# A change to a kernel

A Trainium2 kernel in raw Bass. Each change is traced through the code before it is run; then its result is given, and at the end why.

## The inputs

From the reference program:

~~~python
kernel_name = 'mk_gnn_preln_d1_gnn_r8_7c8c53'
_drawn_inputs = setup_inputs
def setup_inputs(seed: int=0):
    np.random.seed(seed)
    _w = jnp.asarray
    def _rec_inputs():
        import jax
        import jax.numpy as jnp
        _gk = jax.random.key(seed)
        x = -0.0005121 + 1.001 * jax.random.normal(jax.random.fold_in(_gk, 1), (6250, 64), jnp.float32)
        src = jax.random.randint(jax.random.fold_in(_gk, 2), (200000,), 0, 6250, jnp.int32)
        dst = jnp.minimum((6250 * jax.random.uniform(jax.random.fold_in(_gk, 3), (200000,)) ** 2.0).astype(jnp.int32), 49999)
        _o = jnp.argsort(dst, stable=True)
        src = src[_o]
        dst = dst[_o]
        edge_attr_64 = 0.000189758 + 1.00013 * jax.random.normal(jax.random.fold_in(_gk, 12), (200000, 64), jnp.float32)
        return (x, src, dst, edge_attr_64)
    x, src, dst, edge_attr_64 = _rec_inputs()
    def _L0_gnn_setup():
        import jax, jax.numpy as jnp
        import numpy as np
        N_NODES = 6250
        N_EDGES = 100000
        D_NODE = 64
        HID = 64
        N_TGT = 64
        def _init_linear(key, fan_in, fan_out):
            kw, kb = jax.random.split(key)
            bound = 1.0 / np.sqrt(fan_in)
            W = jax.random.uniform(kw, (fan_in, fan_out), minval=-bound, maxval=bound, dtype=jnp.float32)
            b = jax.random.uniform(kb, (fan_out,), minval=-bound, maxval=bound, dtype=jnp.float32)
            return (W, b)
        key = jax.random.key(seed)
        ks = jax.random.split(key, 8)
        x = jax.random.normal(ks[0], (N_NODES, D_NODE), dtype=jnp.float32)
        edge_index = jax.random.randint(ks[1], (2, N_EDGES), 0, N_NODES, dtype=jnp.int64)
        edge_attr = jax.random.normal(ks[2], (N_EDGES, HID), dtype=jnp.float32)
        u = jax.random.normal(ks[3], (1, 16), dtype=jnp.float32)
        batch = jnp.zeros((N_NODES,), dtype=jnp.int64)
        W1a, b1a = _init_linear(ks[4], D_NODE + HID, HID)
        W1b, b1b = _init_linear(ks[5], HID, HID)
        W2a, b2a = _init_linear(ks[6], D_NODE + HID, HID)
        W2b, b2b = _init_linear(ks[7], HID, N_TGT)
        return {'x': x, 'edge_index': edge_index, 'edge_attr': edge_attr, 'u': u, 'batch': batch, 'W1a': W1a, 'b1a': b1a, 'W1b': W1b, 'b1b': b1b, 'W2a': W2a, 'b2a': b2a, 'W2b': W2b, 'b2b': b2b}
    _L0_gnn_all = _L0_gnn_setup()
    _L0_gnn_in = {k: v for k, v in _L0_gnn_all.items() if k in ('u', 'W1a', 'b1a', 'W1b', 'b1b', 'W2a', 'b2a', 'W2b', 'b2b')}
    del _L0_gnn_all
    return {'x': x, 'src': src, 'dst': dst, 'edge_attr_64': edge_attr_64, 'L0_gnn_u': _L0_gnn_in['u'], 'L0_gnn_W1a': _L0_gnn_in['W1a'], 'L0_gnn_b1a': _L0_gnn_in['b1a'], 'L0_gnn_W1b': _L0_gnn_in['W1b'], 'L0_gnn_b1b': _L0_gnn_in['b1b'], 'L0_gnn_W2a': _L0_gnn_in['W2a'], 'L0_gnn_b2a': _L0_gnn_in['b2a'], 'L0_gnn_W2b': _L0_gnn_in['W2b'], 'L0_gnn_b2b': _L0_gnn_in['b2b']}
def setup_inputs(seed=0):
    import zlib
    import numpy as np
    out = dict(_drawn_inputs(seed))
    spreads = {}
    factors = {'edge_attr_64': 8.0,
     'L0_gnn_W1a': 6.748,
     'L0_gnn_b1a': 8.0,
     'L0_gnn_W1b': 2.915,
     'L0_gnn_b1b': 5.064,
     'L0_gnn_b2a': 5.473}
    for name, (base, spread) in spreads.items():
        noise = np.random.default_rng([zlib.crc32(name.encode()), seed]).standard_normal(out[name].shape)
        drawn = base * np.exp(spread * noise) if base else spread * noise
        out[name] = jnp.asarray(drawn.astype(out[name].dtype))
    for name, factor in factors.items():
        out[name] = (out[name] * factor).astype(out[name].dtype)
    return out
~~~

## The kernel

This version passes the check below. Parts that the changes do not touch are left out, as marked.

~~~python
import concourse.bass as bass
from concourse import mybir
from contextlib import ExitStack
N_NODES, D, N_EDGES = 6250, 64, 200000
# ... lines 5 to 18 stand in the diff
NODES = NT * P
# ... lines 20 to 43 stand in the diff
        def pb(name, shape, dt=f32):
            return ctx.enter_context(nc.psum_tensor(name, shape, dt))
        def sem(name):
            return ctx.enter_context(nc.semaphore(name))
        p_table = nc.dram_tensor("p_table", [NODES, D], f32).ap()
        digits = nc.dram_tensor("digits", [4, EDGES], bf16).ap()
        bases = nc.dram_tensor("bases", [1, ALL], i32).ap()
        sums = [nc.dram_tensor(f"sums{k}", [NODES, W], f32).ap() for k in range(TABLES)]
        ident = sb("ident", [P, P])
        upto = sb("upto", [P, P])
        spread = sb("spread", [4, 2, P], bf16)
        wts = sb("wts", [P, WCOLS])
# ... lines 56 to 61 stand in the diff
        xc = sb("xc", [P, NT, D])
        stat = sb("stat", [P, 3, NT])
# ... lines 64 to 93 stand in the diff
        gidx = sb("gidx", [P, RING, TPG], i32)
        grow = sb("grow", [P, RING, TPG, D])
        same = sb("same", [P, 2, TPG, P])
# ... lines 97 to 100 left out
        vv = sb("vv", [P, RING, TPG, W])
        srcs_ps = [pb(f"srcs_ps{b}", [P, 512]) for b in range(2)]
        dsts_ps = [pb(f"dsts_ps{b}", [P, 512]) for b in range(2)]
        z_ps = [pb(f"z_ps{b}", [P, 512]) for b in range(2)]
        c_ps = [pb(f"c_ps{b}", [P, 512]) for b in range(2)]
        (x_in, w_in, src_in, dst_in, rows_in0, rows_in1, digits_out, bases_out, base_in, base_row_in, ptab_out,
# ... lines 107 to 117 stand in the diff
            sem(n) for n in ("h_ready", "ht_raw", "ht_ready", "ht_kept", "p_raw", "p_ready"))
        et_in, wp_in, dig_in, gathered = ([sem(f"{n}{s}") for s in range(RING)] for n in ("et_in", "wp_in", "dig_in", "gathered"))
        scattered = [sem(f"scattered{k}") for k in range(TABLES)]
        ids_ready, onehot_ready, same_ready, z_ready, zsum_ready, gidx_ready, relu_ready, comb_ready, rows_ready, groups_ended, rank_ready = (
            sem(n) for n in ("ids_ready", "onehot_ready", "same_ready", "z_ready", "zsum_ready", "gidx_ready", "relu_ready",
# ... lines 123 to 159 stand in the diff
                    for s in range(RING):
                        g = i * RING + s
                        sp.wait_ge(z_ready, done(g + 1))
                        load(s, g + RING)
                        sp.dma_start(et[0:D, s, :], e_t[:, bass.ds((g + RING) * GE, GE)]).then_inc(et_in[s], 16)
# ... lines 165 to 180 stand in the diff
                nc.gpsimd.memset(upto[:], 1.0).then_inc(consts_ready, 1)
                nc.gpsimd.iota(trash_i[:], pattern=[[0, 1]], base=TRASH, channel_multiplier=1).then_inc(consts_ready, 1)
                nc.gpsimd.iota(wlane_i[:], pattern=[[0, 1]], base=1 - D, channel_multiplier=1).then_inc(consts_ready, 1)
                nc.gpsimd.memset(spread[:], 0.0).then_inc(consts_ready, 1)
                pool.wait_ge(consts_ready, 5)
                nc.gpsimd.affine_select(out=ident[:], in_=ident[:], compare_op=ALU.not_equal, fill=1.0, base=0,
# ... lines 187 to 207 stand in the diff
                            out=grow[:, slot, k, :], out_offset=None, in_=p_table[:, :],
                            in_offset=bass.IndirectOffsetOnAxis(ap=gidx[:, slot, k:k + 1], axis=0),
# ... lines 210 to 220 stand in the diff
                            out_offset=bass.IndirectOffsetOnAxis(ap=sidx[:, slot, k:k + 1], axis=0),
# ... lines 222 to 296 stand in the diff
                    main(z_ready)
                with act.Else():
                    main(zsum_ready)
                def mlp(b, m):
                    act.wait_ge(at_raw, done(m + 1))
                    act.wait_ge(hid_raw, done(m - 1))
                    nc.scalar.activation(at_st[:, b, :], srcs_ps[b][0:W, :], ACT.Copy).then_inc(at_ready, 1)
                    act.wait_ge(hid_raw, done(m + 1))
                    act.wait_ge(res_raw, done(m - 1))
                    nc.scalar.activation(hid_st[0:D, b, :], z_ps[b][0:D, :], ACT.Relu).then_inc(hid_ready, 1)
                turns_of_two(act, mlp)
            @block.vector
            def _(dve):
                steps = [0]
                def step(ins):
# ... lines 312 to 324 stand in the diff
                mean = stat[:, 0, :].rearrange("p (t a) -> p t a", a=1).to_broadcast([P, NT, D])
                step(nc.vector.tensor_tensor(xc[:], xs[:], mean, ALU.subtract))
                step(nc.vector.tensor_tensor(sq, xc[:], xc[:], ALU.mult))
                nc.vector.tensor_reduce(stat[:, 1, :], sq, AX.X, ALU.add).then_inc(var_ready, 1)
                dve.wait_ge(std_ready, 1)
                step(nc.vector.reciprocal(stat[:, 0, :], stat[:, 2, :]))
                def norm(b, m):
# ... lines 332 to 363 stand in the diff
                step(nc.vector.tensor_scalar(basew[:], basew[:], 1.0, None, ALU.subtract))
                def compare(slot, g):
                    b = slot % 2
                    dve.wait_ge(ids_ready, done(g + 1))
                    dve.wait_ge(z_ready, done(g - RING + 1))
                    nc.vector.tensor_scalar(et[D:P, slot, :], dsts_ps[b][D:P, :], basew[D:P, bass.ds(g, 1)], None,
                                            ALU.is_equal).then_inc(onehot_ready, 1)
                    dve.wait_ge(comb_ready, done(g - 1))
                    for k in range(TPG):
                        ins = nc.vector.scalar_tensor_tensor(
# ... lines 374 to 377 left out
                    dve.wait_ge(rank_ready, (g * 2 + 1) + START)
                    nc.vector.scalar_tensor_tensor(out=pick[:, b, :], in0=rank[:, b, :], scalar=1.0,
                                                   in1=src_t[:, bass.ds(g * TPG, TPG)], op0=ALU.is_equal,
                                                   op1=ALU.mult).then_inc(rank_ready, 1)
                    dve.wait_ge(rank_ready, (g * 2 + 2) + START)
                    dve.wait_ge(groups_ended, done(g - RING + 1))
                    nc.vector.tensor_scalar(sidx[:, slot, :], pick[:, b, :], trash[:, 0:1], None, ALU.add).then_inc(same_ready, 1)
                def add(slot, turn, g):
                    b = slot % 2
# ... lines 387 to 417 stand in the diff
                    nc.vector.tensor_tensor(a_st[:, b, :, :], total[:, bass.ds(m * TPG, TPG), :], rcount, ALU.mult).then_inc(a_ready, 1)
                def result(b, m):
                    dve.wait_ge(res_raw, done(m + 1))
# ... lines 421 to 448 stand in the diff
                    t.then_inc(ht_raw, 1)
                def p_rows(b, m):
                    pe.wait_ge(ht_ready, done(m + 1))
                    pe.wait_ge(p_ready, done(m - 1))
                    for k in range(TPG):
# ... lines 454 to 475 stand in the diff
                    pe.wait_ge(same_ready, done(g - 1))
                    nc.tensor.matmul(dsts_ps[b][:], spread[:, 1, :], dig[:, slot, :], start=True, stop=True)
                    nc.tensor.matmul(srcs_ps[b][:], spread[:, 0, :], dig[:, slot, :], start=True, stop=True).then_inc(ids_ready, 1)
                def z(slot, turn, g):
                    b = slot % 2
                    pe.wait_ge(et_in[slot], (turn + 1) * 16)
                    pe.wait_ge(wp_in[slot], (turn + 1) * 16)
                    pe.wait_ge(relu_ready, done(g - 1))
                    pe.wait_ge(onehot_ready, done(g + 1))
                    for k in range(TPG):
                        t = nc.tensor.matmul(z_ps[b][:, k * D:(k + 1) * D], et[:, slot, k * P:(k + 1) * P], wp[:, slot, :],
                                             start=True, stop=True)
                    t.then_inc(z_ready, 1)
                def combine(slot, g):
                    b = slot % 2
                    pe.wait_ge(same_ready, done(g + 1))
                    pe.wait_ge(relu_ready, done(g + 1))
                    pe.wait_ge(rows_ready, done(g - 1))
                    for k in range(TPG):
                        t = nc.tensor.matmul(c_ps[b][:, k * W:(k + 1) * W], same[:, b, k, :], rr[:, b, k, :],
                                             start=True, stop=True)
# ... lines 497 to 512 stand in the diff
                    pe.sem_inc(pe_past, 1)
                    for k in range(TPG):
                        t = nc.tensor.transpose(srcs_ps[b][0:W, k * P:(k + 1) * P], a_st[:, b, k, :], ident[:])
                    t.then_inc(at_raw, 1)
                def mlp(b, m):
# ... lines 518 to 521 left out
                    nc.tensor.matmul(z_ps[b][0:D, :], wc[:], at_st[:, b, :], start=False, stop=True).then_inc(hid_raw, 1)
                    pe.wait_ge(hid_ready, done(m + 1))
                    pe.wait_ge(res_ready, done(m - 1))
                    for k in range(TPG):
# ... lines 526 to 532 stand in the diff
    import concourse.bacc as bacc
    from concourse.bass_utils import run_bass_kernel_spmd
    more = EDGES - N_EDGES
    e_t = np.pad(np.asarray(edge_attr_64), ((0, more), (0, 0))).T
    src_p = np.pad(np.asarray(src), (0, more), constant_values=PAD_NODE)
# ... lines 538 to 550 stand in the diff
    nc = bacc.Bacc("TRN2", target_bir_lowering=False, num_devices=1)
    args = [nc.dram_tensor(n, a.shape, mybir.dt.from_np(a.dtype), kind="ExternalInput").ap() for n, a in arrays.items()]
# ... lines 553 to 556 left out
~~~

## The check

Each version is built for the chip and then run in the instruction-level simulator with its race detector on. The run must end, and the outputs must be finite and agree with the reference within bounds. A version can fail by a data race, a semaphore race, a deadlock, NaN or inf, wrong values, a read of memory that it has not written, or a refusal by the build. The simulator fills memory that was never written with NaN and refuses most reads of bytes that still belong to an earlier tile. The race detector takes semaphore waits and drains, with what follows from them, as order. Queue order serves between TensorE's matmuls and transposes, except in the row-tile case below; on another engine it does not order a compute instruction's write after an earlier compute instruction's read, whatever the distance. It also counts as data races, when nothing orders them, two engines on one PSUM bank and 32-partition quadrant, reads included; two matmuls from different row tiles of one tiling mode into one bank and quadrant; and two Pool instructions in which different Q7 cores both read or both write the same 16 partitions, the cores being counted from each operand's start partition. A wait on an engine's compute instruction covers its earlier compute instructions. Most reads of SBUF or PSUM bytes last written under another tensor's name are refused, padding included.

## Change 1, to the kernel above

~~~diff
--- before.py
+++ after.py
@@ -5,14 +5,15 @@
 P = 128
 TPG = 4
 GE = P * TPG
-RING = 4
-TURNS = -(-N_EDGES // (GE * RING))
-GROUPS = TURNS * RING
-EXTRA = 8
-ALL = GROUPS + EXTRA
+RING = 6
+GROUPS = -(-N_EDGES // GE)
+TURNS = GROUPS // RING
+LEFT = GROUPS % RING
+ROWG = 4
+ROWP = -(-(GROUPS + RING) // ROWG)
+ALL = ROWP * ROWG
 EDGES = ALL * GE
 COLS = EDGES // P
-ROWP = ALL // RING
 NT = -(-N_NODES // P)
 NT += -NT % TPG
 NTURNS = NT // TPG
@@ -20,24 +21,25 @@
 W = D + 1
 PAD_NODE = N_NODES
 TRASH = N_NODES + 1
-REUSE = 1
-TABLES = TPG * REUSE
+TABLES = 6
+LAG = -(-TABLES // TPG)
 WIN = P - D
 START = RING + 1
 EPS = 1e-5
 C_W1A_TOP = 0
 C_W1A_BOT = C_W1A_TOP + D
-C_W1B_T = C_W1A_BOT + RING * D
+C_W1B_T = C_W1A_BOT + D
 C_W2A_TOP = C_W1B_T + W
 C_W2A_BOT = C_W2A_TOP + D
 C_W2B = C_W2A_BOT + D
 WCOLS = C_W2B + D
+CHUNKS = [(0, 1)] + [(m, m + 4) for m in range(1, NTURNS, 4)]
 def done(n):
     return n + START
 def gnn_kernel(nc, x, e_t, src_col, dst_col, src_row, dst_row, weights, out):
     f32, i32, bf16 = mybir.dt.float32, mybir.dt.int32, mybir.dt.bfloat16
     ALU, ACT, AX = mybir.AluOpType, mybir.ActivationFunctionType, mybir.AxisListType
-    assert TRASH + P <= NODES
+    assert TRASH + P <= NODES and RING * TPG % TABLES == 0 and RING % 2 == 0 and NTURNS % 4 == 1
     with ExitStack() as ctx:
         def sb(name, shape, dt=f32):
             return ctx.enter_context(nc.sbuf_tensor(name, shape, dt))
@@ -56,6 +58,7 @@
         wc = sb("wc", [W, D])
         trash_i = sb("trash_i", [P, 1], i32)
         trash = sb("trash", [P, 1])
+        untrash = sb("untrash", [P, 1])
         epsb = sb("epsb", [P, 1])
         ones = sb("ones", [ROWP, P])
         xs = sb("xs", [P, NT, D])
@@ -64,30 +67,27 @@
         h_st = sb("h_st", [P, 2, TPG, D])
         ht_st = sb("ht_st", [W, 2, GE])
         ht = sb("ht", [W, NODES])
-        tab = [sb(f"tab{k}", [P, NT * W]) for k in range(4)]
+        tab = [sb(f"tab{k}", [P, NT * W]) for k in range(TABLES)]
         a_st = sb("a_st", [P, 2, TPG, W])
         at_st = sb("at_st", [W, 2, GE])
-        hid_st = sb("hid_st", [W, 2, GE])
-        sq = tab[1][:, 0:NT * D].rearrange("p (t d) -> p t d", d=D)
+        hid_st = ht_st
+        sq = tab[5][:, 0:NT * D].rearrange("p (t d) -> p t d", d=D)
         srcf = sb("srcf", [P, COLS])
         src_t = sb("src_t", [P, COLS])
-        dsti = sb("dsti", [P, COLS], i32)
+        dsti = tab[5][:, 0:COLS].bitcast(i32)
         basew = sb("basew", [P, ALL])
         base_i = sb("base_i", [P, ALL], i32)
         wlane_i = sb("wlane_i", [P, 1], i32)
         wlane = sb("wlane", [P, 1])
-        glow = sb("glow", [ROWP, 2, RING])
-        glow_i = sb("glow_i", [ROWP, RING], i32)
-        wide = sb("wide", [ROWP, RING])
+        glow = sb("glow", [ROWP, 2, ROWG])
+        glow_i = sb("glow_i", [ROWP, ROWG], i32)
+        wide = sb("wide", [ROWP, ROWG])
         wides = sb("wides", [ROWP, 1])
         fits = sb("fits", [P, 1])
         fits_i = sb("fits_i", [P, 1], i32)
         ids_i = src_t[:].bitcast(i32)
-        row_i = [sb(f"row_i{r}", [ROWP, RING * GE], i32) for r in range(2)]
-        dig_i = tab[3][0:ROWP, 0:RING * GE].bitcast(i32)
-        dig_j = tab[2][0:ROWP, 0:RING * GE].bitcast(i32)
-        dig_b = sb("dig_b", [ROWP, 4, RING * GE], bf16)
-        dstf = tab[1][0:ROWP, 0:RING * GE]
+        row_i = [tab[1 + r][0:ROWP, 0:ROWG * GE].bitcast(i32) for r in range(2)]
+        row_d = [tab[3 + r][0:ROWP, 0:ROWG * GE].bitcast(bf16).rearrange("p (d c) -> p d c", d=2) for r in range(2)]
         et = sb("et", [P, RING, GE])
         wp = sb("wp", [P, RING, D])
         dig = sb("dig", [4, RING, GE], bf16)
@@ -107,11 +107,13 @@
          res_out) = (
             sem(n) for n in ("x_in", "w_in", "src_in", "dst_in", "rows_in0", "rows_in1", "digits_out", "bases_out",
                              "base_in", "base_row_in", "ptab_out", "res_out"))
-        sums_in = [sem(f"sums_in{k}") for k in range(TABLES)]
+        sums_in = [sem(f"sums_in{c}") for c in range(len(CHUNKS))]
         rows_in = [rows_in0, rows_in1]
-        zeros_ready, consts_ready, ones_ready, digits_ready, bases_ready, wides_ready, fits_raw, flag_ready, wc_raw, wc_ready = (
-            sem(n) for n in ("zeros_ready", "consts_ready", "ones_ready", "digits_ready", "bases_ready", "wides_ready",
+        hi_ready, lo_ready = ([sem(f"{n}{r}") for r in range(2)] for n in ("hi_ready", "lo_ready"))
+        zeros_ready, consts_ready, ones_ready, src_ready, bases_ready, wides_ready, fits_raw, flag_ready, wc_raw, wc_ready = (
+            sem(n) for n in ("zeros_ready", "consts_ready", "ones_ready", "src_ready", "bases_ready", "wides_ready",
                              "fits_raw", "flag_ready", "wc_raw", "wc_ready"))
+        pool_sum, ht_ones = sem("pool_sum"), sem("ht_ones")
         dve_step, var_ready, std_ready, pool_past, pe_past = (
             sem(n) for n in ("dve_step", "var_ready", "std_ready", "pool_past", "pe_past"))
         h_ready, ht_raw, ht_ready, ht_kept, p_raw, p_ready = (
@@ -123,37 +125,55 @@
                              "comb_ready", "rows_ready", "groups_ended", "rank_ready"))
         total_ready, a_ready, at_raw, at_ready, hid_raw, hid_ready, res_raw, res_ready = (
             sem(n) for n in ("total_ready", "a_ready", "at_raw", "at_ready", "hid_raw", "hid_ready", "res_raw", "res_ready"))
+        def ended(t):
+            return 16 * (1 + len(range(t, GROUPS * TPG, TABLES)))
+        def main_loop(eng, step):
+            with eng.Fori(0, TURNS) as i:
+                for s in range(RING):
+                    step(s, i, i * RING + s)
+            for s in range(LEFT):
+                step(s, TURNS, TURNS * RING + s)
         def turns_of_two(eng, turn):
             with eng.Fori(0, NTURNS // 2) as i:
                 for b in range(2):
                     turn(b, i * 2 + b)
             if NTURNS % 2:
                 turn(0, NTURNS - 1)
+        def one_ahead(eng, first, second):
+            first(0, 0)
+            with eng.Fori(0, NTURNS // 2) as i:
+                for b in range(2):
+                    first(1 - b, i * 2 + b + 1)
+                    second(b, i * 2 + b)
+            second(0, NTURNS - 1)
         with nc.Block() as block:
             @block.sync
             def _(sp):
+                sp.dma_start(row_i[0], dst_row).then_inc(rows_in[0], 16)
                 sp.dma_start(xs[:], x.rearrange("(p t) d -> p t d", t=NT)).then_inc(x_in, 16)
-                for r, row in enumerate((dst_row, src_row)):
-                    sp.dma_start(row_i[r][:], row).then_inc(rows_in[r], 16)
+                sp.dma_start(row_i[1], src_row).then_inc(rows_in[1], 16)
                 sp.dma_start(wts[:], weights).then_inc(w_in, 16)
-                sp.dma_start(dsti[:], dst_col).then_inc(dst_in, 16)
                 for s in range(RING):
                     sp.dma_start(et[0:D, s, :], e_t[:, s * GE:(s + 1) * GE]).then_inc(et_in[s], 16)
                 sp.wait_ge(bases_ready, 1)
-                sp.dma_start(bases.rearrange("a (p r) -> (a p) r", r=RING), glow_i[:]).then_inc(bases_out, 16)
-                sp.wait_ge(digits_ready, 2)
-                sp.dma_start(digits[2:4].rearrange("r (p c) -> p r c", p=ROWP), dig_b[:, 2:4, :]).then_inc(digits_out, 16)
-                sp.wait_ge(digits_ready, 4)
-                sp.dma_start(digits[0:2].rearrange("r (p c) -> p r c", p=ROWP), dig_b[:, 0:2, :]).then_inc(digits_out, 16)
+                sp.dma_start(bases.rearrange("a (p r) -> (a p) r", r=ROWG), glow_i[:]).then_inc(bases_out, 16)
                 sp.wait_ge(bases_out, 16)
                 sp.dma_start(base_i[:], bases.to_broadcast([P, ALL])).then_inc(base_in, 16)
+                table, half = p_table.rearrange("(p t) d -> p t d", t=NT), NTURNS // 2
+                for m, n in ((0, half), (half, NTURNS)):
+                    sp.wait_ge(p_ready, done(n))
+                    sp.dma_start(table[:, m * TPG:n * TPG, :], xc[:, m * TPG:n * TPG, :]).then_inc(ptab_out, 16)
+                for r, at in enumerate((2, 0)):
+                    sp.wait_ge(hi_ready[r], 1)
+                    sp.wait_ge(lo_ready[r], 1)
+                    sp.dma_start(digits[at:at + 2].rearrange("d (p c) -> p d c", p=ROWP), row_d[r]).then_inc(digits_out, 16)
                 sp.wait_ge(base_in, 16)
                 sp.wait_ge(digits_out, 32)
+                sp.wait_ge(ptab_out, 32)
                 def load(slot, g):
                     base = sp.value_load(base_i[0:1, bass.ds(g, 1)], min_val=0, max_val=N_NODES - 1)
                     sp.dma_start(dig[:, slot, :], digits[:, bass.ds(g * GE, GE)]).then_inc(dig_in[slot], 16)
                     sp.dma_start(wp[D:P, slot, :], p_table[bass.ds(base, WIN), :]).then_inc(wp_in[slot], 16)
-                sp.wait_ge(ptab_out, 16)
                 for s in range(RING):
                     load(s, s)
                 with sp.Fori(0, TURNS) as i:
@@ -165,16 +185,23 @@
                 for s in range(RING):
                     for ring in (et_in, wp_in, dig_in):
                         sp.wait_ge(ring[s], 16 * (TURNS + 1))
-                for k in range(TABLES):
-                    sp.wait_ge(scattered[k], 16 * (GROUPS // REUSE + 1))
-                    sp.dma_start(tab[k][:], sums[k].rearrange("(p t) w -> p (t w)", t=NT)).then_inc(sums_in[k], 16)
-                sp.wait_ge(res_ready, done(NTURNS))
+                sp.wait_ge(relu_ready, done(GROUPS + 1))
+                for t in range(TABLES):
+                    sp.wait_ge(scattered[t], ended(t))
+                for c, (m, n) in enumerate(CHUNKS):
+                    for t in range(TABLES):
+                        sp.dma_start(tab[t][:, m * TPG * W:n * TPG * W],
+                                     sums[t].rearrange("(p t) w -> p (t w)", t=NT)[:, m * TPG * W:n * TPG * W]
+                                     ).then_inc(sums_in[c], 16)
                 full = N_NODES // NT
                 rest = N_NODES - full * NT
-                sp.dma_start(out[0:full * NT, :].rearrange("(p t) d -> p t d", t=NT), xc[0:full, :, :]).then_inc(res_out, 16)
+                rows = out[0:full * NT, :].rearrange("(p t) d -> p t d", t=NT)
+                for m, n in ((0, CHUNKS[-1][0]), CHUNKS[-1]):
+                    sp.wait_ge(res_ready, done(n))
+                    sp.dma_start(rows[:, m * TPG:n * TPG, :], xc[0:full, m * TPG:n * TPG, :]).then_inc(res_out, 16)
                 sp.dma_start(out[full * NT:, :].rearrange("(p t) d -> p t d", t=rest),
                              xc[full:full + 1, 0:rest, :]).then_inc(res_out, 16)
-                sp.wait_ge(res_out, 32)
+                sp.wait_ge(res_out, 48)
             @block.gpsimd
             def _(pool):
                 nc.gpsimd.memset(ident[:], 0.0).then_inc(consts_ready, 1)
@@ -187,21 +214,22 @@
                                         pattern=[[-1, P]], channel_multiplier=1).then_inc(consts_ready, 1)
                 nc.gpsimd.affine_select(out=upto[:], in_=upto[:], compare_op=ALU.is_ge, fill=0.0, base=0,
                                         pattern=[[-1, P]], channel_multiplier=1).then_inc(consts_ready, 1)
-                nc.gpsimd.affine_select(out=spread[:], in_=spread[:], compare_op=ALU.not_equal, fill=float(P), base=0,
+                nc.gpsimd.affine_select(out=spread[:], in_=spread[:], compare_op=ALU.not_equal, fill=1.0, base=0,
                                         pattern=[[-2, 2], [0, P]], channel_multiplier=1).then_inc(consts_ready, 1)
                 pool.wait_ge(consts_ready, 8)
                 nc.gpsimd.affine_select(out=spread[:], in_=spread[:], compare_op=ALU.not_equal, fill=1.0, base=-1,
                                         pattern=[[-2, 2], [0, P]], channel_multiplier=1).then_inc(consts_ready, 1)
+                nc.gpsimd.tensor_copy(trash[:], trash_i[:]).then_inc(consts_ready, 1)
+                nc.gpsimd.tensor_copy(wlane[:], wlane_i[:]).then_inc(consts_ready, 1)
+                pool.wait_ge(consts_ready, 11)
+                nc.gpsimd.tensor_scalar(untrash[:], trash[:], -1.0, None, ALU.mult).then_inc(consts_ready, 1)
                 nc.gpsimd.memset(tab[0][:], 0.0).then_inc(zeros_ready, 1)
                 pool.wait_ge(zeros_ready, 1)
+                pool.wait_ge(x_in, 16)
                 for k in range(TABLES):
                     pool.dma_start(sums[k].rearrange("(p t) w -> p (t w)", t=NT), tab[0][:]).then_inc(scattered[k], 16)
-                pool.sem_inc(ht_kept, START)
-                def keep(b, m):
-                    pool.wait_ge(ht_ready, done(m + 1))
-                    nc.gpsimd.tensor_copy(ht[:, bass.ds(m * GE, GE)], ht_st[:, b, :]).then_inc(ht_kept, 1)
-                pool.wait_ge(ones_ready, 5)
-                turns_of_two(pool, keep)
+                pool.wait_ge(consts_ready, 12)
+                nc.gpsimd.memset(ht[D:W, :], 1.0).then_inc(ht_ones, 1)
                 def gather(slot):
                     for k in range(TPG):
                         nc.gpsimd.indirect_dma_start(
@@ -210,11 +238,11 @@
                         ).then_inc(gathered[slot], 16)
                 def scatter(slot, turn, g):
                     for k in range(TPG):
-                        t = (slot % REUSE) * TPG + k
+                        before, t = divmod(slot * TPG + k, TABLES)
                         if k == 0:
                             pool.wait_ge(same_ready, done(g + 1))
                             pool.wait_ge(rows_ready, done(g + 1))
-                        pool.wait_ge(scattered[t], (turn * (RING // REUSE) + slot // REUSE + 1) * 16)
+                        pool.wait_ge(scattered[t], (turn * (RING * TPG // TABLES) + before + 1) * 16)
                         pool.sem_inc(pool_past, 1)
                         nc.gpsimd.indirect_dma_start(
                             out=sums[t][:, :],
@@ -222,75 +250,77 @@
                             in_=vv[:, slot, k, :], in_offset=None, compute_op=ALU.add,
                         ).then_inc(scattered[t], 16)
                     pool.sem_inc(groups_ended, 1)
-                pool.sem_inc(groups_ended, START - REUSE)
+                pool.sem_inc(groups_ended, START - LAG)
+                pool.wait_ge(ht_ones, 1)
                 pool.wait_ge(flag_ready, 1)
                 fit = pool.value_load(fits_i[0:1, 0:1], min_val=0, max_val=1)
                 with pool.If(fit == 1):
-                    with pool.Fori(0, TURNS) as i:
-                        for s in range(RING):
-                            scatter(s, i, i * RING + s)
+                    main_loop(pool, scatter)
                 with pool.Else():
-                    pool.wait_ge(ptab_out, 16)
-                    pool.wait_ge(gidx_ready, done(0))
+                    pool.dma_start(dsti, dst_col).then_inc(dst_in, 16)
+                    pool.wait_ge(ptab_out, 32)
+                    pool.wait_ge(gidx_ready, done(1))
                     for s in range(RING - 1):
                         gather(s)
-                    with pool.Fori(0, TURNS) as i:
-                        for s in range(RING):
-                            g = i * RING + s
-                            pool.wait_ge(gidx_ready, done(g))
-                            pool.wait_ge(zsum_ready, done(g))
-                            pool.sem_inc(pool_past, 1)
-                            gather((s + RING - 1) % RING)
-                            scatter(s, i, g)
-                    for s in range(RING - 1):
-                        pool.wait_ge(gathered[s], 16 * TPG * (TURNS + 1))
-                    pool.wait_ge(gathered[RING - 1], 16 * TPG * TURNS)
+                    def both(slot, turn, g):
+                        pool.wait_ge(gidx_ready, done(g + 1))
+                        pool.wait_ge(zsum_ready, done(g))
+                        pool.sem_inc(pool_past, 1)
+                        gather((slot + RING - 1) % RING)
+                        scatter(slot, turn, g)
+                    main_loop(pool, both)
+                    for s in range(RING):
+                        pool.wait_ge(gathered[s], 16 * TPG * len(range(s, GROUPS + RING - 1, RING)))
+                for c, (m, n) in enumerate(CHUNKS):
+                    part = slice(m * TPG * W, n * TPG * W)
+                    pool.wait_ge(sums_in[c], 16 * TABLES)
+                    for t in (4, 5):
+                        nc.gpsimd.tensor_tensor(tab[3][:, part], tab[3][:, part], tab[t][:, part], ALU.add).then_inc(pool_sum, 1)
+                        pool.wait_ge(pool_sum, 2 * c + t - 3)
             @block.scalar
             def _(act):
                 act.dma_start(ids_i, src_col).then_inc(src_in, 16)
                 act.sem_inc(ht_ready, START)
-                act.sem_inc(p_ready, START)
+                act.sem_inc(ht_kept, START)
                 act.sem_inc(relu_ready, START)
                 act.sem_inc(rows_ready, START)
                 act.sem_inc(at_ready, START)
                 act.sem_inc(hid_ready, START)
+                for r in range(2):
+                    act.wait_ge(rows_in[r], 16)
+                    nc.scalar.activation(row_d[r][:, 0, :], row_i[r], ACT.Copy).then_inc(hi_ready[r], 1)
+                act.wait_ge(src_in, 16)
+                nc.scalar.activation(srcf[:], ids_i, ACT.Copy).then_inc(src_ready, 1)
+                act.wait_ge(src_ready, 1)
+                act.wait_ge(consts_ready, 12)
+                nc.scalar.activation(src_t[:], srcf[:], ACT.Identity, bias=untrash[:]).then_inc(src_ready, 1)
                 act.wait_ge(w_in, 16)
-                act.wait_ge(ones_ready, 1)
+                bottom = wts[0:D, C_W1A_BOT:C_W1A_BOT + D].rearrange("p (r d) -> p r d", r=1).to_broadcast([D, RING, D])
+                nc.scalar.activation(wp[0:D, :, :], bottom, ACT.Copy).then_inc(wc_ready, 1)
+                act.wait_ge(wc_raw, 1)
+                nc.scalar.activation(wc[:], c_ps[0][0:W, 0:D], ACT.Copy).then_inc(wc_ready, 1)
+                act.wait_ge(ones_ready, 4)
                 act.wait_ge(var_ready, 1)
                 nc.scalar.activation(stat[:, 2, :], stat[:, 1, :], ACT.Sqrt, bias=epsb[:], scale=1.0 / D).then_inc(std_ready, 1)
-                def p_rows(b, m):
+                def h_keep(b, m):
                     act.wait_ge(ht_raw, done(m + 1))
-                    act.wait_ge(ht_kept, done(m - 1))
                     act.wait_ge(p_raw, done(m - 1))
                     nc.scalar.activation(ht_st[0:D, b, :], srcs_ps[b][0:D, :], ACT.Relu).then_inc(ht_ready, 1)
-                def p_keep(b, m):
-                    act.wait_ge(p_raw, done(m + 1))
-                    nc.scalar.activation(xc[:, bass.ds(m * TPG, TPG), :],
-                                         z_ps[b][:, 0:TPG * D].rearrange("p (t d) -> p t d", d=D), ACT.Copy).then_inc(p_ready, 1)
-                def p_turn(b, m):
-                    p_rows(b, m)
-                    p_keep(b, m)
-                turns_of_two(act, p_turn)
-                act.wait_ge(p_ready, done(NTURNS))
-                act.dma_start(p_table.rearrange("(p t) d -> p t d", t=NT), xc[:]).then_inc(ptab_out, 16)
-                nc.scalar.activation(wp[0:D, :, :], wts[0:D, C_W1A_BOT:C_W1A_BOT + RING * D].rearrange("p (r d) -> p r d", d=D),
-                                     ACT.Copy).then_inc(wc_ready, 1)
-                act.wait_ge(wc_raw, 1)
-                nc.scalar.activation(wc[:], c_ps[0][0:W, 0:D], ACT.Copy).then_inc(wc_ready, 1)
+                    nc.scalar.activation(ht[0:D, bass.ds(m * GE, GE)], srcs_ps[b][0:D, :], ACT.Relu).then_inc(ht_kept, 1)
+                turns_of_two(act, h_keep)
                 def main(summed):
                     def relu(b, g):
                         act.wait_ge(summed, done(g + 1))
                         nc.scalar.activation(rr[:, b, :, 0:D], z_ps[b][:, 0:TPG * D].rearrange("p (t d) -> p t d", d=D),
                                              ACT.Relu).then_inc(relu_ready, 1)
+                    def step(slot, turn, g):
+                        act.wait_ge(comb_ready, done(g + 1))
+                        act.wait_ge(groups_ended, done(g - RING + 1))
+                        nc.scalar.activation(vv[:, slot, :, :], c_ps[slot % 2][:, 0:TPG * W].rearrange("p (t w) -> p t w", w=W),
+                                             ACT.Copy).then_inc(rows_ready, 1)
+                        relu((slot + 1) % 2, g + 1)
                     relu(0, 0)
-                    with act.Fori(0, TURNS) as i:
-                        for s in range(RING):
-                            g = i * RING + s
-                            act.wait_ge(comb_ready, done(g + 1))
-                            act.wait_ge(groups_ended, done(g - RING + 1))
-                            nc.scalar.activation(vv[:, s, :, :], c_ps[s % 2][:, 0:TPG * W].rearrange("p (t w) -> p t w", w=W),
-                                                 ACT.Copy).then_inc(rows_ready, 1)
-                            relu((s + 1) % 2, g + 1)
+                    main_loop(act, step)
                 act.wait_ge(flag_ready, 1)
                 fit = act.value_load(fits_i[0:1, 0:1], min_val=0, max_val=1)
                 with act.If(fit == 1):
@@ -312,13 +342,20 @@
                     steps[0] += 1
                     ins.then_inc(dve_step, 1)
                     dve.wait_ge(dve_step, steps[0])
-                for s in (h_ready, onehot_ready, same_ready, zsum_ready, gidx_ready, rank_ready, a_ready, res_ready):
+                for s in (h_ready, p_ready, onehot_ready, same_ready, zsum_ready, gidx_ready, rank_ready, a_ready, res_ready):
                     dve.sem_inc(s, START)
                 nc.vector.memset(epsb[:], EPS).then_inc(ones_ready, 1)
                 nc.vector.memset(ones[:], 1.0).then_inc(ones_ready, 1)
-                for st in (ht_st, hid_st):
-                    nc.vector.memset(st[D:W, :, :], 1.0).then_inc(ones_ready, 1)
+                nc.vector.memset(ht_st[D:W, :, :], 1.0).then_inc(ones_ready, 1)
                 nc.vector.memset(rr[:, :, :, D:W], 1.0).then_inc(ones_ready, 1)
+                dve.wait_ge(rows_in[0], 16)
+                by_group = row_i[0].rearrange("p (r c) -> p r c", r=ROWG)
+                step(nc.vector.tensor_reduce(glow[:, 0, :], by_group, AX.X, ALU.min))
+                nc.vector.tensor_copy(glow_i[:], glow[:, 0, :]).then_inc(bases_ready, 1)
+                step(nc.vector.tensor_reduce(glow[:, 1, :], by_group, AX.X, ALU.max))
+                step(nc.vector.tensor_tensor(wide[:], glow[:, 1, :], glow[:, 0, :], ALU.subtract))
+                step(nc.vector.tensor_scalar(wide[:], wide[:], float(WIN - 1), None, ALU.is_gt))
+                nc.vector.tensor_reduce(wides[:], wide[:], AX.X, ALU.add).then_inc(wides_ready, 1)
                 dve.wait_ge(x_in, 16)
                 step(nc.vector.tensor_reduce(stat[:, 0, :], xs[:], AX.X, ALU.add))
                 step(nc.vector.tensor_scalar(stat[:, 0, :], stat[:, 0, :], 1.0 / D, None, ALU.mult))
@@ -332,32 +369,20 @@
                     dve.wait_ge(ht_raw, done(m - 1))
                     rstd = stat[:, 0, bass.ds(m * TPG, TPG)].rearrange("p (t a) -> p t a", a=1).to_broadcast([P, TPG, D])
                     nc.vector.tensor_tensor(h_st[:, b, :, :], xc[:, bass.ds(m * TPG, TPG), :], rstd, ALU.mult).then_inc(h_ready, 1)
-                turns_of_two(dve, norm)
-                dve.wait_ge(rows_in[0], 16)
-                step(nc.vector.tensor_copy(dstf, row_i[0][:]))
-                by_group = dstf.rearrange("p (r c) -> p r c", r=RING)
-                step(nc.vector.tensor_reduce(glow[:, 0, :], by_group, AX.X, ALU.min))
-                nc.vector.tensor_copy(glow_i[:], glow[:, 0, :]).then_inc(bases_ready, 1)
-                step(nc.vector.tensor_reduce(glow[:, 1, :], by_group, AX.X, ALU.max))
-                for r, at in enumerate((2, 0)):
-                    dve.wait_ge(rows_in[r], 16)
-                    nc.vector.tensor_scalar(dig_i, row_i[r][:], 7, None, ALU.arith_shift_right)
-                    step(nc.vector.tensor_scalar(dig_j, row_i[r][:], P - 1, None, ALU.bitwise_and))
-                    nc.vector.tensor_copy(dig_b[:, at, :], dig_i).then_inc(digits_ready, 1)
-                    nc.vector.tensor_copy(dig_b[:, at + 1, :], dig_j).then_inc(digits_ready, 1)
-                    dve.wait_ge(digits_ready, 2 * r + 2)
-                step(nc.vector.tensor_tensor(wide[:], glow[:, 1, :], glow[:, 0, :], ALU.subtract))
-                step(nc.vector.tensor_scalar(wide[:], wide[:], float(WIN - 1), None, ALU.is_gt))
-                nc.vector.tensor_reduce(wides[:], wide[:], AX.X, ALU.add).then_inc(wides_ready, 1)
+                def p_keep(b, m):
+                    dve.wait_ge(p_raw, done(m + 1))
+                    nc.vector.tensor_scalar(xc[:, bass.ds(m * TPG, TPG), :],
+                                            z_ps[b][:, 0:TPG * D].rearrange("p (t d) -> p t d", d=D), 1.0, None,
+                                            ALU.mult).then_inc(p_ready, 1)
+                one_ahead(dve, norm, p_keep)
+                for r in range(2):
+                    dve.wait_ge(hi_ready[r], 1)
+                    nc.vector.tensor_tensor(row_d[r][:, 1, :], row_i[r], row_d[r][:, 0, :], ALU.subtract).then_inc(lo_ready[r], 1)
                 dve.wait_ge(fits_raw, 1)
                 step(nc.vector.tensor_scalar(fits[:], c_ps[1][:, 0:1], 0.0, None, ALU.is_equal))
                 nc.vector.tensor_copy(fits_i[:], fits[:]).then_inc(flag_ready, 1)
-                dve.wait_ge(consts_ready, 9)
-                dve.wait_ge(src_in, 16)
-                nc.vector.tensor_copy(wlane[:], wlane_i[:])
-                nc.vector.tensor_copy(trash[:], trash_i[:])
-                step(nc.vector.tensor_copy(srcf[:], ids_i))
-                step(nc.vector.tensor_scalar(src_t[:], srcf[:], trash[:, 0:1], None, ALU.subtract))
+                dve.wait_ge(consts_ready, 12)
+                dve.wait_ge(src_ready, 2)
                 dve.wait_ge(base_in, 16)
                 step(nc.vector.tensor_copy(basew[:], base_i[:]))
                 step(nc.vector.tensor_scalar(basew[:], basew[:], wlane[:, 0:1], fits[:, 0:1], ALU.add, ALU.mult))
@@ -387,31 +412,34 @@
                     dve.wait_ge(z_ready, done(g + 1))
                     dve.wait_ge(gathered[slot], (turn + 1) * (16 * TPG))
                     z = z_ps[b][:, 0:TPG * D].rearrange("p (t d) -> p t d", d=D)
+                    nc.vector.tensor_scalar(gidx[:, slot, :], dsti[:, bass.ds((g + RING) * TPG, TPG)], 1.0, None,
+                                            ALU.mult).then_inc(gidx_ready, 1)
                     nc.vector.tensor_tensor(z, z, grow[:, slot, :, :], ALU.add).then_inc(zsum_ready, 1)
-                    nc.vector.tensor_copy(gidx[:, slot, :], dsti[:, bass.ds((g + RING) * TPG, TPG)]).then_inc(gidx_ready, 1)
                 fit = dve.value_load(fits_i[0:1, 0:1], min_val=0, max_val=1)
                 with dve.If(fit == 1):
                     compare(0, 0)
-                    with dve.Fori(0, TURNS) as i:
-                        for s in range(RING):
-                            compare((s + 1) % RING, i * RING + s + 1)
+                    main_loop(dve, lambda slot, turn, g: compare((slot + 1) % RING, g + 1))
                 with dve.Else():
                     dve.wait_ge(dst_in, 16)
                     nc.vector.tensor_copy(gidx[:].rearrange("p r t -> p (r t)"), dsti[:, 0:RING * TPG]).then_inc(gidx_ready, 1)
                     compare(0, 0)
                     add(0, 0, 0)
-                    with dve.Fori(0, TURNS) as i:
-                        for s in range(RING):
-                            g = i * RING + s
-                            compare((s + 1) % RING, g + 1)
-                            add((s + 1) % RING, i + (s + 1) // RING, g + 1)
-                dve.wait_ge(sums_in[0], 16)
-                for k in range(1, TABLES):
-                    dve.wait_ge(sums_in[k], 16)
-                    step(nc.vector.tensor_tensor(tab[0][:], tab[0][:], tab[k][:], ALU.add))
+                    def compare_add(slot, turn, g):
+                        compare((slot + 1) % RING, g + 1)
+                        add((slot + 1) % RING, turn + (slot + 1) // RING, g + 1)
+                    main_loop(dve, compare_add)
                 total = tab[0][:].rearrange("p (t w) -> p t w", w=W)
-                step(nc.vector.tensor_scalar(stat[:, 1, :], total[:, :, D], 1.0, None, ALU.max))
-                step(nc.vector.reciprocal(stat[:, 2, :], stat[:, 1, :]))
+                def sum_tables(c):
+                    m, n = CHUNKS[c]
+                    part = slice(m * TPG * W, n * TPG * W)
+                    tiles = slice(m * TPG, n * TPG)
+                    dve.wait_ge(sums_in[c], 16 * TABLES)
+                    for t in (1, 2):
+                        step(nc.vector.tensor_tensor(tab[0][:, part], tab[0][:, part], tab[t][:, part], ALU.add))
+                    dve.wait_ge(pool_sum, 2 * (c + 1))
+                    step(nc.vector.tensor_tensor(tab[0][:, part], tab[0][:, part], tab[3][:, part], ALU.add))
+                    step(nc.vector.tensor_scalar(stat[:, 1, tiles], total[:, tiles, D], 1.0, None, ALU.max))
+                    step(nc.vector.reciprocal(stat[:, 2, tiles], stat[:, 1, tiles]))
                 def mean_of(b, m):
                     dve.wait_ge(at_raw, done(m - 1))
                     rcount = stat[:, 2, bass.ds(m * TPG, TPG)].rearrange("p (t a) -> p t a", a=1).to_broadcast([P, TPG, W])
@@ -421,28 +449,28 @@
                     nc.vector.tensor_tensor(xc[:, bass.ds(m * TPG, TPG), :],
                                             c_ps[b][:, 0:TPG * D].rearrange("p (t d) -> p t d", d=D),
                                             xs[:, bass.ds(m * TPG, TPG), :], ALU.add).then_inc(res_ready, 1)
+                sum_tables(0)
                 mean_of(0, 0)
-                def res_turn(b, m):
-                    mean_of(1 - b, m + 1)
-                    result(b, m)
-                with dve.Fori(0, (NTURNS - 1) // 2) as i:
-                    for b in range(2):
-                        res_turn(b, i * 2 + b)
-                if NTURNS % 2 == 0:
-                    res_turn(0, NTURNS - 2)
+                for c in range(1, len(CHUNKS)):
+                    sum_tables(c)
+                    with dve.Fori(0, 2) as i:
+                        for b in range(2):
+                            m = CHUNKS[c][0] + i * 2 + b
+                            mean_of(1 - b, m)
+                            result(b, m - 1)
                 result((NTURNS - 1) % 2, NTURNS - 1)
             @block.tensor
             def _(pe):
                 for s in (ht_raw, p_raw, ids_ready, z_ready, comb_ready, at_raw, hid_raw, res_raw):
                     pe.sem_inc(s, START)
-                pe.wait_ge(consts_ready, 9)
-                pe.wait_ge(ones_ready, 5)
+                pe.wait_ge(consts_ready, 12)
+                pe.wait_ge(ones_ready, 4)
                 pe.wait_ge(w_in, 16)
                 nc.tensor.matmul(c_ps[0][0:W, 0:D], wts[0:D, C_W1B_T:C_W1B_T + W], wts[0:D, C_W2A_BOT:C_W2A_BOT + D],
                                  start=True, stop=True).then_inc(wc_raw, 1)
                 def transposes(b, m):
                     pe.wait_ge(h_ready, done(m + 1))
-                    pe.wait_ge(ht_ready, done(m - 1))
+                    pe.wait_ge(ht_kept, done(m - 1))
                     pe.sem_inc(pe_past, 1)
                     for k in range(TPG):
                         t = nc.tensor.transpose(srcs_ps[b][0:D, k * P:(k + 1) * P], h_st[:, b, k, :], ident[:])
@@ -454,22 +482,13 @@
                         t = nc.tensor.matmul(z_ps[b][:, k * D:(k + 1) * D], ht_st[:, b, k * P:(k + 1) * P],
                                              wts[0:W, C_W1A_TOP:C_W1A_TOP + D], start=True, stop=True)
                     t.then_inc(p_raw, 1)
-                def one_ahead(first, second):
-                    first(0, 0)
-                    with pe.Fori(0, (NTURNS - 1) // 2) as i:
-                        for b in range(2):
-                            first(1 - b, i * 2 + b + 1)
-                            second(b, i * 2 + b)
-                    if NTURNS % 2 == 0:
-                        first(1, NTURNS - 1)
-                        second(0, NTURNS - 2)
-                    second((NTURNS - 1) % 2, NTURNS - 1)
-                one_ahead(transposes, p_rows)
                 pe.wait_ge(wides_ready, 1)
                 nc.tensor.matmul(c_ps[1][:, 0:1], ones[:], wides[:], start=True, stop=True).then_inc(fits_raw, 1)
+                one_ahead(pe, transposes, p_rows)
                 pe.wait_ge(wc_ready, 2)
                 pe.wait_ge(flag_ready, 1)
                 pe.wait_ge(p_ready, done(NTURNS))
+                pe.wait_ge(ht_kept, done(NTURNS))
                 def ids(slot, turn, g):
                     b = slot % 2
                     pe.wait_ge(dig_in[slot], (turn + 1) * 16)
@@ -497,16 +516,15 @@
                     t.then_inc(comb_ready, 1)
                 ids(0, 0, 0)
                 z(0, 0, 0)
-                with pe.Fori(0, TURNS) as i:
-                    for s in range(RING):
-                        g = i * RING + s
-                        nxt, turn = (s + 1) % RING, i + (s + 1) // RING
-                        ids(nxt, turn, g + 1)
-                        combine(s, g)
-                        z(nxt, turn, g + 1)
+                def group(slot, turn, g):
+                    nxt, its_turn = (slot + 1) % RING, turn + (slot + 1) // RING
+                    ids(nxt, its_turn, g + 1)
+                    combine(slot, g)
+                    z(nxt, its_turn, g + 1)
+                main_loop(pe, group)
                 pe.wait_ge(relu_ready, done(GROUPS + 1))
                 pe.wait_ge(same_ready, done(GROUPS + 1))
-                pe.wait_ge(ht_kept, done(NTURNS))
+                pe.wait_ge(ht_ones, 1)
                 def mean_t(b, m):
                     pe.wait_ge(a_ready, done(m + 1))
                     pe.wait_ge(at_ready, done(m - 1))
@@ -526,7 +544,7 @@
                         t = nc.tensor.matmul(c_ps[b][:, k * D:(k + 1) * D], hid_st[:, b, k * P:(k + 1) * P],
                                              wts[0:W, C_W2B:C_W2B + D], start=True, stop=True)
                     t.then_inc(res_raw, 1)
-                one_ahead(mean_t, mlp)
+                one_ahead(pe, mean_t, mlp)
 def kernel(x, src, dst, edge_attr_64, L0_gnn_u, L0_gnn_W1a, L0_gnn_b1a, L0_gnn_W1b, L0_gnn_b1b, L0_gnn_W2a, L0_gnn_b2a,
            L0_gnn_W2b, L0_gnn_b2b):
     import numpy as np
@@ -538,13 +556,13 @@
     dst_p = np.pad(np.asarray(dst), (0, more), mode="edge")
     w1a, w1b, w2a, w2b = (np.asarray(w) for w in (L0_gnn_W1a, L0_gnn_W1b, L0_gnn_W2a, L0_gnn_W2b))
     b1a, b1b, b2a, b2b = (np.asarray(b)[None] for b in (L0_gnn_b1a, L0_gnn_b1b, L0_gnn_b2a, L0_gnn_b2b))
-    parts = [np.concatenate([w1a[:D], b1a])] + [w1a[D:]] * RING + [np.concatenate([w1b, b1b]).T, np.concatenate([w2a[:D], b2a]), w2a[D:],
+    parts = [np.concatenate([w1a[:D], b1a])] + [w1a[D:]] + [np.concatenate([w1b, b1b]).T, np.concatenate([w2a[:D], b2a]), w2a[D:],
                                                                   np.concatenate([w2b, b2b])]
     arrays = {
         "x": np.pad(np.asarray(x), ((0, NODES - N_NODES), (0, 0))),
         "e_t": e_t,
         "src_col": src_p.reshape(COLS, P).T, "dst_col": dst_p.reshape(COLS, P).T,
-        "src_row": src_p.reshape(ROWP, RING * GE), "dst_row": dst_p.reshape(ROWP, RING * GE),
+        "src_row": src_p.reshape(ROWP, ROWG * GE), "dst_row": dst_p.reshape(ROWP, ROWG * GE),
         "weights": np.concatenate([np.pad(p, ((0, P - len(p)), (0, 0))) for p in parts], axis=1),
     }
     arrays = {"in_" + n: np.ascontiguousarray(a) for n, a in arrays.items()}
~~~

### Trace

1. The hunks, in order.
 - Constants: RING 6, GROUPS 391, TURNS 65, LEFT 1, ROWG 4, ROWP 100, ALL 400, COLS 1600, NT 52, NTURNS 13, TABLES 6, LAG 2, START 7; CHUNKS (0,1),(1,5),(5,9),(9,13).
 - Buffers: `hid_st = ht_st`; `sq` and `dsti` in tab[5]; `row_i` in tab[1..2]; `row_d` in tab[3..4]; new `untrash`.
 - Semaphores: hi_ready, lo_ready, src_ready, pool_sum, ht_ones; `sums_in` per chunk.
 - SP: new load order, split p_table store, chunked sums, split result store.
 - Pool: fill 1.0, constants, ht ones row, six-table scatter, part of the table sum.
 - ACT: high parts, src_t, direct writes to `ht`.
 - DVE: ranges early, p_keep, low parts, chunked sum.
 - PE: reordered setup, `group`, shared one_ahead. Host: layouts.

2. Space. Gone per partition: row_i 16384 B, dig_b 16384, dsti 6400, hid_st 4096, weights 768, in all 44032. Added: two tables 27040, et 4096, wp 512, dig 2048, grow 2048, vv 2080 and small items, about 37.9 KB. The total shrinks.

3. Are the ids still exact? ACT writes `row_d[r][:, 0, :]` as bf16(id); DVE writes id minus that. Ids stay below 8192, where bf16 spacing is at most 32, so the remainder is at most 16 and exact in bf16. Both `spread` fills are now 1.0, so the K=4 matmul gives hi+lo. `digits[2:4]` takes dst and `digits[0:2]` src, which match spread rows 2,3 and 0,1.

4. Constants on Pool: five increments, a wait at 5, three selects to 8, a wait at 8, then spread 9, trash 10, wlane 11, a wait at 11, untrash 12. Every reader waits 12. `ones_ready` receives epsb, ones, ht_st, rr: 4, and ACT and PE wait 4. `src_t` shares bytes with `ids_i`; ACT reads them into srcf, waits `src_ready` 1, then overwrites. DVE waits 2. These counts close.

5. Aliases in the tables. `row_i` DMAs land in tab[1], tab[2]; `row_d` lies in tab[3], tab[4]; sq in tab[5], zeros in tab[0]. No overlap in the setup. The later sums DMAs follow SP's waits on hi_ready, lo_ready, `digits_out` 32, p_ready (after sq's last read) and `scattered`, which includes the zero stores. In the Else, dsti is loaded after flag_ready, which follows sq on DVE, and its last read precedes the zsum increment that leads to relu_ready. All bytes are written under the tab tensors themselves, so the name rule is met.

6. Node phase. PE: transposes(0), transposes(1), p_rows(0). transposes(1) waits `ht_kept` done(0)=7, preset by ACT. For m=2 it waits done(1)=8, given after both ACT reads of srcs_ps[0]. `ht_st[b]` is rewritten after p_raw done(m-1). DVE: norm(0), norm(1), p_keep(0). Can p_keep(m) overwrite xc under norm(m)'s read, both on DVE? h_ready, ht_raw, ht_ready, p_raw lead from the read back to DVE, so the write is ordered. z_ps[b] is reused only after p_ready done(m-1). Last: first reaches m=12, then second(0,12). No cycle: the range matmul precedes this on PE and needs only DVE's earlier wides_ready, while fits is read later.

7. p_table: SP waits done(6) and stores tiles 0:24, then done(13) and stores 24:52. The window loads follow `ptab_out` 32. DVE's later result writes to xc hang behind those loads through wp_in and PE.

8. Main loop counts. SP loads slot s once, then 65 times: 66 loads. PE's last trip is group(0,65,390), asking for ids(1,65,391) and z(1,65,391) with waits (65+1)*16, which is met. SP's highest load is group 395, below 400. relu(1,391) waits done(392), which z(391) supplies, and compare(391) comes from DVE's last trip.

9. Scatter. Global index is turn*24 + slot*4 + k, so t is index mod 6 and the prior uses are turn*4 + before; the wait (turn*4+before+1)*16 is exact. First trip: k=0, t=0, wait 16 for the zero store. Group 1, k=2: index 6, t=0, wait 32. Last group: indices 1560..1563, t=0..3. Totals in `ended`: 16*(1+261) for t=0..3, 16*(1+260) for 4 and 5.

10. Does `groups_ended` promise too much? After scatter(G) the value is 7-2+G+1, hence done(G-1), claiming groups through G-2. scatter(G) waited for indices 4G-6..4G-3 and scatter(G-1) for 4G-10..4G-7, together covering G-2's 4G-8..4G-5. The promise is true. ACT at g waits done(g-5)=g+2, reached after scatter(g-4), which needs only rows through g-4. Thus vv and sidx slots are neither overwritten early nor deadlocked.

11. Else branch: first gathers wait gidx_ready done(1)=8, the preset plus the initial copy. both(g) gathers g+5, whose ids come with add(g-1), giving done(g+1). The largest dsti column is (391+6)*4+4=1592, below 1600. With dst following 6250*u^2, 512 edges span about 32 nodes at most on average, so the fitting branch is expected anyway.

12. Tail sums. Each chunk adds 6*16=96 to its own sums_in; Pool and DVE wait the full 96. The Trainium skill's PSUM and DMA pages point to full counts for DMA data, and no partial count is used (DMA: Bandwidth & Descriptors). Pool adds tab[4], tab[5] to tab[3], waits 2c+t-3: 1,2 then 3,4. DVE adds 1 and 2 to tab[0], each stepped, waits 2(c+1), adds tab[3]. All six tables enter once. These operands are SBUF, legal for Pool.

13. Tail turns: m=1: mean_of(1,1), result(0,0); m=4: mean_of(0,4), result(1,3); chunk 3 ends at m=12, then result(0,12). Parity holds since each chunk after the first begins odd. PE reads mean_t one ahead, needing only means already issued. Result stores: tiles 0:36 after done(9), 36:52 after done(13), then the partial row of 10 tiles; three DMAs make 48. Partitions 0..119 and 120 give 6240+10 rows.

14. `ht`: ACT writes rows 0:64, Pool row 64; PE waits ht_kept done(13) and ht_ones. `hid_st` shares ht_st: row 64 stays one; ACT's first hid write waits hid_raw done(1), a PE increment after every p_rows. PSUM reuse: ids after ht_kept, z after p_ready, combine after wc_ready 2 and flag_ready, mlp after relu_ready done(392), which on ACT follows the c_ps read of 390.

15. Operands: int32 input to ACT Copy with bf16 output, int32 minus bf16 on DVE and an int32 min reduce are computed in fp32, exact below 2^24. The VectorE page of the Trainium skill states that fp32 arithmetic and limit. The bf16 bitcast halves cleanly. Lines 97 to 100 and 518 to 521 are not printed and stay unjudged.

16. Weighing. No fault was found. The riskiest new access is reuse of vv slots with six tables and LAG 2, closed by `pool.wait_ge(scattered[t], ...)` before each lagged increment. Residual risk lies in builder treatment of mixed dtypes. The forecast is a pass.

Verdict before the run: it passes the check (chance of passing: 87 in 100).

### Result

The version passed the check.

## Why change 1 passed

A near version failed with a data race:

~~~text
RaceCondition: Serialization hazard (Pool instruction with Q7 core 4 writing SBUF partitions 64-79 then Pool instruction with Q7 core 0 writing SBUF partitions 64-79): the earlier instruction is Pool instruction #18 and engine Pool is only synchronized with Pool instructions through #16 when the current instruction issues; two Q7 cores both reading, or both writing, the same 16 SBUF partitions at the same time can corrupt data and hang the Pool engine (seen on trn2 hardware). Make the Pool engine wait for the earlier instruction's completion before it issues the current one.
Earlier instruction:
[cut]
~~~

From that version to this one (the hunks that bear on the fault; 7 others are left out):

~~~diff
--- before.py
+++ after.py
@@ -114,5 +114,5 @@
             sem(n) for n in ("zeros_ready", "consts_ready", "ones_ready", "src_ready", "bases_ready", "wides_ready",
                              "fits_raw", "flag_ready", "wc_raw", "wc_ready"))
-        pool_sum = sem("pool_sum")
+        pool_sum, ht_ones = sem("pool_sum"), sem("ht_ones")
         dve_step, var_ready, std_ready, pool_past, pe_past = (
             sem(n) for n in ("dve_step", "var_ready", "std_ready", "pool_past", "pe_past"))
@@ -225,9 +225,10 @@
                 nc.gpsimd.tensor_scalar(untrash[:], trash[:], -1.0, None, ALU.mult).then_inc(consts_ready, 1)
                 nc.gpsimd.memset(tab[0][:], 0.0).then_inc(zeros_ready, 1)
-                nc.gpsimd.memset(ht[D:W, :], 1.0).then_inc(ones_ready, 1)
                 pool.wait_ge(zeros_ready, 1)
                 pool.wait_ge(x_in, 16)
                 for k in range(TABLES):
                     pool.dma_start(sums[k].rearrange("(p t) w -> p (t w)", t=NT), tab[0][:]).then_inc(scattered[k], 16)
+                pool.wait_ge(consts_ready, 12)
+                nc.gpsimd.memset(ht[D:W, :], 1.0).then_inc(ht_ones, 1)
                 def gather(slot):
                     for k in range(TPG):
@@ -251,4 +252,5 @@
                     pool.sem_inc(groups_ended, 1)
                 pool.sem_inc(groups_ended, START - LAG)
+                pool.wait_ge(ht_ones, 1)
                 pool.wait_ge(flag_ready, 1)
                 fit = pool.value_load(fits_i[0:1, 0:1], min_val=0, max_val=1)
~~~

The easy place to break is `nc.gpsimd.memset(ht[D:W, :], 1.0)`. Its operand starts at partition 64, so by the check's counting from the operand's start partition Q7 core 0 serves 64-79. In `memset(tab[0][:], 0.0)` and in the `untrash` `tensor_scalar`, which start at partition 0, core 4 writes those partitions.

The near version issued all three with no wait in between. Its message names exactly this: core 4 writing 64-79, then core 0 writing 64-79, with Pool synchronized only through #16. The later instruction is the `ht` memset. The earlier one, #18, is likely the `tab[0]` memset, since the detail is cut; the `untrash` write has the same shape.

This version covers both. `pool.wait_ge(zeros_ready, 1)` now stands before the `ht` memset and closes the `tab[0]` write, and, since a wait on an engine's compute instruction covers its earlier compute instructions, the `untrash` write too; `pool.wait_ge(consts_ready, 12)` waits on that write directly. The `ht` memset raises its own `ht_ones`, and `pool.wait_ge(ht_ones, 1)` precedes the branch and the later Pool adds that start at partition 0.

The deciding rule comes from the message. The GPSIMD page agrees that consecutive Pool instructions are no barrier between cores.

On a chip. No chip run of this version is shown, and a pass in the simulator leaves that open.

The trace in hindsight. The forecast was right, but no step tested the core hazard. Step 4 counted the Pool semaphores and step 14 checked `ht_ones` only for PE.

Step 11, "largest dsti column is (391+6)*4+4=1592": that is the exclusive end, and the largest column read is 1591.

Step 12, "PSUM and DMA pages point to full counts": the full count of 16 is on the DMA page; the PSUM page only says that DMA cannot reach PSUM.

Step 16 named the `vv` slots as the riskiest access; the near version's run shows a closer one, the `ht` memset.

The pass settles the doubt about mixed dtypes in the builder. Step 15 left the unprinted lines unjudged.

To carry over. When a change adds a Pool instruction whose operand starts at a partition other than that of its unwaited Pool neighbours, map cores to partitions from each start and check for a wait or an explicit drain after every earlier Pool instruction that writes the same 16 partitions as it does, or reads the same ones as it does, and for one before the next Pool instruction that does so.
